# A change to a kernel

A Trainium2 kernel in raw Bass. Each change is traced through the code before it is run; then its result is given, and at the end why.

## The inputs

The reference program's inputs, by name, type and shape:

~~~text
x: float32 [4, 1024, 512]
ctx_1024: float32 [4, 64, 512]
fside_Bx16xSxS2_0: float32 [4, 16, 1024, 64]
L0_xattn_wq: float32 [512, 1024]
L0_xattn_bq: float32 [1024]
L0_xattn_wk: float32 [512, 1024]
L0_xattn_bk: float32 [1024]
L0_xattn_wv: float32 [512, 1024]
L0_xattn_bv: float32 [1024]
L0_xattn_wo: float32 [1024, 512]
L0_xattn_bo: float32 [512]
L0_xattn_ln_g: float32 [512]
L0_xattn_ln_b: float32 [512]
L1_xattn_ln1_g: float32 [512]
L1_xattn_ln1_b: float32 [512]
L1_xattn_ln2_g: float32 [512]
L1_xattn_ln2_b: float32 [512]
L1_xattn_ln3_g: float32 [512]
L1_xattn_ln3_b: float32 [512]
L1_xattn_a1_wq: float32 [512, 512]
L1_xattn_a1_wk: float32 [512, 512]
L1_xattn_a1_wv: float32 [512, 512]
L1_xattn_a1_wo: float32 [512, 512]
L1_xattn_a1_bo: float32 [512]
L1_xattn_a2_wq: float32 [512, 512]
L1_xattn_a2_wk: float32 [512, 512]
L1_xattn_a2_wv: float32 [512, 512]
L1_xattn_a2_wo: float32 [512, 512]
L1_xattn_a2_bo: float32 [512]
L1_xattn_ff_w1: float32 [512, 4096]
L1_xattn_ff_b1: float32 [4096]
L1_xattn_ff_w2: float32 [2048, 512]
L1_xattn_ff_b2: float32 [512]
L1_xattn_d_q1: float32 [1]
L1_xattn_d_k1: float32 [1]
L1_xattn_d_v1: float32 [1]
L1_xattn_d_w1: float32 [1]
L1_xattn_d_q2: float32 [1]
L1_xattn_d_k2: float32 [1]
L1_xattn_d_v2: float32 [1]
L1_xattn_d_w2: float32 [1]
~~~

## The kernel

This version passes the check below. Parts that the changes do not touch are left out, as marked.

~~~python
from contextlib import ExitStack
import concourse.bass as bass
from concourse import mybir
F32 = mybir.dt.float32
F32R = mybir.dt.float32r
BF16 = mybir.dt.bfloat16
FP16 = mybir.dt.float16
ALU = mybir.AluOpType
ACT = mybir.ActivationFunctionType
AX = mybir.AxisListType.X
P = 128
B, S, D = 4, 1024, 512
SC = 64
H = 16
DK0, DH = 64, 32
CH = 512
NC = S // CH
NT = CH // P
KT = D // P
PAIRS = H // 2
HG = H // 4
FF = 2048
FT = FF // P
KEYT = S // P
UNITS = HG * NT * 4
ROUND = 12582912.0
HALF = 1024.0
EPS0, EPS1 = 1e-6, 1e-5
Q_LOW, Q_HIGH = -128.0, 127.0
W_HIGH = 255.0
RAW, SPLIT = 2, 2
def weight_blocks():
    def whole(name, row, col):
        return (name, row, col, col + 256)
    blocks = [whole("k0", 0, 0), whole("k0", 0, 512), whole("v0", 0, 0), whole("v0", 0, 512),
              whole("k2", 0, 0), whole("v2", 0, 0)]
    for _ in range(NC):
        blocks += [whole("q0", 0, 0), whole("q0", 0, 512), whole("o0", 0, 0), whole("o0", 512, 0),
                   whole("q1", 0, 0), whole("k1", 0, 0), whole("v1", 0, 0)]
    for _ in range(NC):
        blocks += [whole("o1", 0, 0), whole("q2", 0, 0), whole("o2", 0, 0)]
        up = [("f1", 0, 256 * i, FF + 256 * i) for i in range(FF // 256)]
        down = [whole("f2", 512 * j, 0) for j in range(FF // 512)]
        blocks += up[0:4] + down[0:1] + up[4:6] + down[1:2] + up[6:8] + down[2:4]
    return blocks
BLOCKS = weight_blocks()
NBLK = len(BLOCKS)
A_BLK = 7
C_BLK = (NBLK - 6 - NC * A_BLK) // NC
FIRST_A = [6 + A_BLK * c for c in range(NC)]
LO_BY_DVE = (1, 2, 3, 4, 5, 6)
HI_BY_ACT = LO_BY_DVE + tuple(n + 4 for n in FIRST_A)
HI_NORM_DVE = (0, 1)
DOWN = (7, 10, 13, 14)
FIRST_C = [6 + NC * A_BLK + C_BLK * c for c in range(NC)]
def before(blocks, n):
    return n - sum(1 for i in blocks if i < n)
def bank_fills():
    fills = [("ctxT", 0), ("k0", 0, 1), ("k0", 1, 2), ("v0", 0, 3), ("k0T", 7), ("v0", 1, 4), ("k2", 5), ("v2", 6), ("k2T", 0)]
    for c in range(NC):
        fills += [("xT", c, k, k) for k in range(KT)]
        for m in range(PAIRS):
            fills += [("q0", c, m, m % 2), ("s0", c, m, 2 + m % 2), ("p0T", c, m, 4 + m % 2), ("c0", c, m, 6 + m % 2)]
        fills += [("o0", c, t, t) for t in range(NT)]
        fills += [("h1T", c, k, 4 + k) for k in range(KT)]
        fills += [("q1", c, m, m) for m in range(KT)]
        fills += [("k1", c, m, 4 + m) for m in range(KT)]
        fills += [("v1", c, t, t) for t in range(NT)]
    for c in range(NC):
        fills += [("s1", c, u, 2 * (u % 3)) for u in range(UNITS)]
        fills += [("p1T", c, u, 4 if u >= UNITS - 7 and u % 2 else 6) for u in range(UNITS)]
        fills += [("a1", c, g, 7) for g in range(HG)]
        fills += [("o1", c, t, t) for t in range(NT)]
        fills += [("h2T", c, k, 4 + k) for k in range(KT)]
        fills += [("q2", c, m, m) for m in range(KT)]
        for t in range(NT):
            fills += [("s2", c, t, 4 + 2 * (t % 2)), ("p2T", c, t, t % 2), ("a2", c, t, 2 + t % 2)]
        fills += [("o2", c, t, t) for t in range(NT)]
        fills += [("h3T", c, k, 4 + k) for k in range(KT)]
        for i in range(FT):
            fills += [("g", c, i, 4 + 2 * (i % 2)), ("a", c, i, 5 + 2 * (i % 2))]
        fills += [("f2", c, t, t) for t in range(NT)]
    place, count = {}, [0] * 8
    for *key, bank in fills:
        place[tuple(key)] = (bank, count[bank])
        count[bank] += 1
    return place, count
FILL, FILLS = bank_fills()
def tmp_order():
    order = []
    for c in range(NC):
        order += [("q0", c, m) for m in range(PAIRS)] + [("h1T", c, k) for k in range(KT)]
    for c in range(NC):
        for kind in ("a1", "h2T", "a2", "h3T"):
            order += [(kind, c, k) for k in range(4)]
    return {key: n for n, key in enumerate(order)}
TMP = tmp_order()
def norm_order():
    order = []
    for c in range(NC):
        for t in range(NT):
            order += [(2 * c, t), (2 * c + 1, t)]
    order += [(j, t) for j in range(2 * NC, 4 * NC) for t in range(NT)]
    return {key: n for n, key in enumerate(order)}
NORM = norm_order()
# ... lines 106 to 118 left out
BLOCK_END, PARTIALS = block_ends()
ORDER = {key: n for n, key in enumerate(FILL)}
EARLY = 2
N_CONST = 7 + 9 + 8
class Signal:
    def __init__(self, sem, per_batch, credit=0):
        self.sem, self.per_batch, self.credit = sem, per_batch, credit
    def at(self, b, k):
        assert k + self.credit >= 1
        return b * self.per_batch + (k + self.credit)
def build(nc, a, out):
    ctx = ExitStack()
    with ctx:
        def sb(name, shape, dt=F32):
            return ctx.enter_context(nc.sbuf_tensor(name, shape, dt))
        def sem(name):
            return ctx.enter_context(nc.semaphore(name))
        def signal(name, per_batch, credit=0):
            return Signal(sem(name), per_batch, credit)
        w_raw = [sb(f"w_raw{i}", [P, 4, 512]) for i in range(RAW)]
        w_hi = [sb(f"w_hi{i}", [P, 4, 512], F32R) for i in range(SPLIT)]
        w_lo = [sb(f"w_lo{i}", [P, 4, 512], F32R) for i in range(SPLIT)]
        x = sb("x", [P, NC * NT, D])
        q1 = sb("q1", [P, HG, S], BF16)
        k1 = sb("k1", [P, HG, S], BF16)
        v1 = sb("v1", [P, KEYT, D], BF16)
        ht_hi = sb("ht_hi", [P, KT, CH], F32R)
        ht_lo = sb("ht_lo", [P, KT, CH], F32R)
# ... lines 147 to 176 left out
        rr = [sb(f"row_scale{i}", [P, H]) for i in range(NT)]
        mx1 = sb("mx1", [P, 4])
        nb1 = sb("nb1", [P, 4])
        sum1 = sb("sum1", [P, 8])
        den1 = sb("den1", [P, 8])
        rec1 = sb("rec1", [P, 8])
        def scope(items):
            with ExitStack() as s:
                return [s.enter_context(nc.sbuf_tensor(n, sh, dt)) for n, sh, dt in items]
        _, z = scope([("pad_c0", [P, 2 * PAIRS, CH], F32), ("z", [P, NT, D], F32)])
        c0_hi, c0_lo, q0h0, q0h1, q0l0, q0l1, p0h0, p0h1, p0l0, p0l1, e00, e01, e02, e03, f0, f1 = scope(
            [("c0_hi", [P, PAIRS, CH], F32R), ("c0_lo", [P, PAIRS, CH], F32R)]
            + [(f"q0_{n}", [P, CH], F32R) for n in ("hi0", "hi1", "lo0", "lo1")]
            + [(f"p0_{n}", [P, CH], F32R) for n in ("hi0", "hi1", "lo0", "lo1")]
            + [(f"e0_{i}", [P, NT, 2, SC], F32) for i in range(4)]
# ... lines 192 to 194 left out
        NE, NH = 8, 4
# ... lines 196 to 206 left out
        (_, _, qt0, qt1) = scope([("pad_z", [P, NT, D], F32), ("pad_q2", [P, 12 * 1024 // 4], F32),
                                  ("qt0", [P, CH], F32), ("qt1", [P, CH], F32)])
        kv_tmp, qt = [kv_tmp0, kv_tmp1, kv_tmp2], [qt0, qt1]
        psum = ctx.enter_context(nc.psum_tensor("psum", [P, 8, 512], F32))
        waits_over = sem("waits_over")
        consts_loaded, consts_ready, ident_ready = sem("consts_loaded"), sem("consts_ready"), sem("ident_ready")
        raw_loaded = [signal(f"raw_loaded{i}", 32 * NBLK // RAW) for i in range(RAW)]
        w_split = signal("w_split", NBLK - len(LO_BY_DVE), 2)
        w_split_dve = signal("w_split_dve", len(LO_BY_DVE))
        w_hi_act = signal("w_hi_act", len(HI_BY_ACT))
        partial = signal("partial", PARTIALS, 1)
        w_hi_done = signal("w_hi_done", NBLK - len(HI_BY_ACT))
        ctx_loaded = signal("ctx_loaded", 16)
        x_loaded = [signal(f"x_loaded{c}", 16) for c in range(NC)]
        out_stored = [signal(f"out_stored{c}", 16, 16) for c in range(NC)]
        f_loaded = [signal(f"f_loaded{i}", 32 * NC * PAIRS // 2) for i in range(2)]
        filled = [signal(f"filled{i}", FILLS[i], 1) for i in range(8)]
        emptied = [signal(f"emptied{i}", FILLS[i], 1) for i in range(8)]
# ... lines 225 to 236 left out
        z_ready = signal("z_ready", NC * 3 * NT)
# ... lines 238 to 250 left out
        def bank(i):
            return psum[:, i, :]
        def wait_filled(eng, b, key):
            i, n = FILL[key]
            eng.wait_ge(filled[i].sem, filled[i].at(b, n + 1))
        def wait_emptied(eng, b, key):
            i, n = FILL[key]
            eng.wait_ge(emptied[i].sem, emptied[i].at(b, n + 1))
        def wait_block_split(eng, b, n):
            if n in LO_BY_DVE:
                eng.wait_ge(w_split_dve.sem, w_split_dve.at(b, LO_BY_DVE.index(n) + 1))
            else:
                eng.wait_ge(w_split.sem, w_split.at(b, before(LO_BY_DVE, n + 1)))
        def wait_block_used(eng, b, n):
            kind, *rest = BLOCK_END[n]
            back = 0 if n >= 0 else 1
            if kind == "partial":
                eng.wait_ge(partial.sem, partial.at(b, rest[0] + 1 - back * PARTIALS))
            else:
                i, m = FILL[BLOCK_END[n]]
                eng.wait_ge(filled[i].sem, filled[i].at(b, m + 1 - back * FILLS[i]))
        def wait_split(eng, b, key):
            eng.wait_ge(tmp_used.sem, tmp_used.at(b, TMP[key] + 1))
        def halves(row, c1, c2, w):
            src = a[w][row:row + 512]
            return [src[:, c1:c1 + 256].rearrange("(k p) n -> p k n", p=P),
                    src[:, c2:c2 + 256].rearrange("(k p) n -> p k n", p=P)]
        W_NAMES = {"q0": "L0_xattn_wq", "k0": "L0_xattn_wk", "v0": "L0_xattn_wv", "o0": "L0_xattn_wo",
                   "q1": "L1_xattn_a1_wq", "k1": "L1_xattn_a1_wk", "v1": "L1_xattn_a1_wv", "o1": "L1_xattn_a1_wo",
                   "q2": "L1_xattn_a2_wq", "k2": "L1_xattn_a2_wk", "v2": "L1_xattn_a2_wv", "o2": "L1_xattn_a2_wo",
                   "f1": "L1_xattn_ff_w1", "f2": "L1_xattn_ff_w2"}
        block = ctx.enter_context(nc.Block())
        @block.sync
        def _(sp):
            with sp.Fori(0, B) as b:
                def load_block(n):
                    wait_block_split(sp, b, n - RAW)
                    name, row, c1, c2 = BLOCKS[n]
                    for i, src in enumerate(halves(row, c1, c2, W_NAMES[name])):
                        sp.dma_start(w_raw[n % RAW][:, :, 256 * i:256 * i + 256], src).then_inc(raw_loaded[n % RAW].sem, 16)
                def load_bias(c, m):
                    n = c * PAIRS + m
                    if n >= 2:
                        wait_emptied(sp, b, ("s0", (n - 2) // PAIRS, (n - 2) % PAIRS))
                    for h in range(2):
                        src = a["fside"][bass.ds(b, 1), 2 * m + h, c * CH:(c + 1) * CH, :]
                        sp.dma_start(fbias[n % 2][:, :, h, :], src.rearrange("o (t p) s -> p (o t) s", p=P)
                                     ).then_inc(f_loaded[n % 2].sem, 16)
                def load_x(c):
                    sp.wait_ge(out_stored[c].sem, out_stored[c].at(b, 0))
                    sp.dma_start(x[:, c * NT:(c + 1) * NT, :],
                                 a["x"][bass.ds(b, 1), c * CH:(c + 1) * CH, :].rearrange("o (t p) d -> p (o t) d", p=P)
                                 ).then_inc(x_loaded[c].sem, 16)
                load_block(0)
                load_block(1)
                wait_block_used(sp, b, -2)
                sp.dma_start(ctx_sb[:], a["ctx"][bass.ds(b, 1)].rearrange("o s d -> (o s) d")).then_inc(ctx_loaded.sem, 16)
                load_x(0)
                for n in range(2, 6):
                    load_block(n)
                for c in range(NC):
                    n = FIRST_A[c]
                    load_block(n)
                    load_block(n + 1)
                    if c + 1 < NC:
                        load_x(c + 1)
                    for m in (0, 1, 2):
                        load_bias(c, m)
                    load_block(n + 2)
                    for m in (3, 4):
                        load_bias(c, m)
                    load_block(n + 3)
                    for m in (5, 6, 7):
                        load_bias(c, m)
                    for i in (4, 5, 6):
                        load_block(n + i)
                for n in range(FIRST_C[0], NBLK):
                    load_block(n)
            for c in range(NC):
                sp.wait_ge(out_stored[c].sem, 16 + 16 * B)
        @block.gpsimd
        def _(pool):
            pool.memset(ident[:], 0.0).then_inc(ident_ready, 1)
            pool.memset(mhalf[:], -0.5).then_inc(ident_ready, 1)
            pool.wait_ge(ident_ready, 2)
            pool.affine_select(out=ident[:], in_=ident[:], compare_op=ALU.not_equal, fill=1.0, base=0,
                               pattern=[[-1, P]], channel_multiplier=1).then_inc(ident_ready, 1)
            pool.sem_inc(w_split.sem, w_split.credit)
            with pool.Fori(0, B) as b:
                def split_hi(n):
                    pool.wait_ge(raw_loaded[n % RAW].sem, raw_loaded[n % RAW].at(b, 32 * (n // RAW + 1)))
                    wait_block_used(pool, b, n - SPLIT)
                    pool.sem_inc(waits_over, 1)
                    pool.tensor_scalar(w_hi[n % SPLIT][:], w_raw[n % RAW][:], 1.0, 0.0, ALU.mult, ALU.add
                                       ).then_inc(w_hi_done.sem, 1)
                def split_lo(n, k=slice(0, 4)):
                    if n in HI_BY_ACT:
                        pool.wait_ge(w_hi_act.sem, w_hi_act.at(b, HI_BY_ACT.index(n) + 1))
                        pool.sem_inc(waits_over, 1)
                    else:
                        pool.wait_ge(w_hi_done.sem, w_hi_done.at(b, before(HI_BY_ACT, n + 1)))
                    ins = pool.tensor_tensor(w_lo[n % SPLIT][:, k], w_raw[n % RAW][:, k], w_hi[n % SPLIT][:, k].bitcast(F32),
                                             ALU.subtract)
                    if k.stop == 4:
                        ins.then_inc(w_split.sem, 1)
                def split(n):
                    split_hi(n)
                    split_lo(n)
                def rsqrt(j, t):
                    pool.wait_ge(var_ready.sem, var_ready.at(b, NORM[j, t] + 1))
                    pool.tensor_tensor(rstd[:, t:t + 1], ve[:, t:t + 1], mhalf[:, t:t + 1], ALU.pow).then_inc(rstd_ready.sem, 1)
                def add_bias(c, bias):
                    xc = x[:, c * NT:(c + 1) * NT, :]
                    row = rows[bias][:].rearrange("p (o d) -> p o d", o=1).broadcast_to((P, NT, D))
                    pool.tensor_tensor(xc, xc, row, ALU.add).then_inc(bias_added.sem, 1)
                def wait_normalised(n):
                    pool.wait_ge(z_ready.sem, z_ready.at(b, n * NT))
                def scale_unit(c, u):
                    n = c * UNITS + u
                    pool.wait_ge(rec_ready.sem, rec_ready.at(b, n // 4 + 1))
                    if u >= NH:
                        wait_filled(pool, b, ("p1T", c, u - NH))
                    pool.sem_inc(waits_over, 1)
                    pool.tensor_scalar(w1[u % NH][:], e1[u % NE][:], rec1[:, u % 8:u % 8 + 1], HALF,
                                       ALU.mult, ALU.add).then_inc(w1_ready.sem, 1)
                split(0)
                for c in range(NC):
# ... lines 378 to 383 left out
                    for m in range(PAIRS):
                        n = c * PAIRS + m
                        pool.wait_ge(sum0_ready.sem, sum0_ready.at(b, n + 1))
                        pool.sem_inc(waits_over, 1)
                        e = e0[m % 4][:].rearrange("p t h s -> p (t h) s")
                        r = rr[m % 2][:, 0:2 * NT].rearrange("p (g o) -> p g o", o=1).broadcast_to((P, 2 * NT, SC))
                        pool.tensor_tensor(e, e, r, ALU.mult).then_inc(p0_ready.sem, 1)
                        if m in (2, 6):
                            split_hi(n0 + 2 + m // 4)
# ... lines 393 to 402 left out
                for c in range(NC):
# ... lines 404 to 417 left out
                    for t in range(NT):
                        pool.wait_ge(sum2_ready.sem, sum2_ready.at(b, c * NT + t + 1))
                        pool.sem_inc(waits_over, 1)
                        e = e2[t][:]
                        r = rr[t][:].rearrange("p (h o) -> p h o", o=1).broadcast_to((P, H, SC))
                        pool.tensor_tensor(e, e, r, ALU.mult).then_inc(scaled2.sem, 1)
                        pool.wait_ge(scaled2.sem, scaled2.at(b, c * NT + t + 1))
                        if t >= 2:
                            wait_filled(pool, b, ("p2T", c, t - 2))
                        pool.sem_inc(waits_over, 1)
                        pool.tensor_scalar(w2[t % 2][:], e.rearrange("p h s -> p (h s)"), 1.0, HALF, ALU.mult, ALU.add
                                           ).then_inc(w2_ready.sem, 1)
# ... lines 430 to 439 left out
        def _(act):
# ... lines 441 to 448 left out
                act.dma_start(delta[:, i:i + 1], a[n].partition_broadcast(P)).then_inc(consts_loaded, 16)
                n_const += 1
            assert n_const == N_CONST
            act.wait_ge(consts_ready, 1)
            act.sem_inc(out_stored[0].sem, 16)
            act.sem_inc(out_stored[1].sem, 16)
            with act.Fori(0, B) as b:
                def to_tmp(key, hi, view=lambda v: v, **kw):
                    n = TMP[key]
                    wait_filled(act, b, key)
                    act.wait_ge(tmp_used.sem, tmp_used.at(b, n + 1 - 2))
                    i = FILL[key][0]
                    if hi is not None:
                        act.activation(hi, view(bank(i)), ACT.Identity, **kw)
                    act.activation(tmp[n % 2][:], bank(i), ACT.Identity, **kw).then_inc(emptied[i].sem, 1)
                def norm_T(kind, c, g, bb):
                    for k in range(KT):
                        key = (kind, c, k)
                        to_tmp(key, None if k in HI_NORM_DVE else ht_hi[:, k, :], scale=cols[g][:, k:k + 1], bias=cols[bb][:, k:k + 1])
                def block_hi(n):
                    act.wait_ge(raw_loaded[n % RAW].sem, raw_loaded[n % RAW].at(b, 32 * (n // RAW + 1)))
                    wait_block_used(act, b, n - SPLIT)
                    act.activation(w_hi[n % SPLIT][:], w_raw[n % RAW][:], ACT.Copy).then_inc(w_hi_act.sem, 1)
                def to_rows(key, dst):
                    wait_filled(act, b, key)
                    i = FILL[key][0]
                    act.activation(dst, bank(i)[0:SC, :], ACT.Copy).then_inc(emptied[i].sem, 1)
                wait_filled(act, b, ("ctxT",))
                src = bank(0)[:, 0:KT * SC].rearrange("p (k s) -> p k s", s=SC)
                act.activation(ht_hi[:, :, 0:SC], src, ACT.Copy)
                act.activation(ht_hi[:, :, SC:2 * SC], src, ACT.Copy).then_inc(xhi_done.sem, 1)
                block_hi(1)
                block_hi(2)
# ... lines 482 to 488 left out
                for c in range(NC):
                    for k in range(KT):
                        wait_filled(act, b, ("xT", c, k))
                        act.activation(ht_hi[:, k, :], bank(k), ACT.Copy).then_inc(xhi_done.sem, 1)
                    for s in range(PAIRS + 5):
                        if s < PAIRS:
# ... lines 495 to 501 left out
                        if 0 <= m < PAIRS:
                            wait_filled(act, b, ("p0T", c, m))
                            act.activation(p0_hi[m % 2][:], bank(4 + m % 2), ACT.Copy).then_inc(phi_done.sem, 1)
                        m = s - 5
                        if 0 <= m < PAIRS:
                            wait_filled(act, b, ("c0", c, m))
                            act.activation(c0_hi[:, m, :], bank(6 + m % 2), ACT.Copy).then_inc(chi_done.sem, 1)
                    block_hi(FIRST_A[c] + 4)
                    norm_T("h1T", c, "L1_xattn_ln1_g", "L1_xattn_ln1_b")
                for c in range(NC):
# ... lines 512 to 541 left out
                        wait_filled(act, b, ("g", c, i))
                        g = FILL["g", c, i][0]
                        act.activation(gate[i % 2][:], bank(g), ACT.Gelu, bias=cols["L1_xattn_ff_b1"][:, FT + i:FT + i + 1]
                                       ).then_inc(emptied[g].sem, 1)
                    for t in range(NT):
                        wait_emptied(act, b, ("f2", c, t))
                    act.dma_start(out[bass.ds(b, 1), c * CH:(c + 1) * CH, :].rearrange("o (t p) d -> p (o t) d", p=P),
                                  x[:, c * NT:(c + 1) * NT, :]).then_inc(out_stored[c].sem, 16)
        @block.vector
        def _(dve):
            steps = [0]
            def link(ins):
                steps[0] += 1
                ins.then_inc(step, 1)
                return ins
            def landed():
                dve.wait_ge(step, steps[0])
            def restart():
                landed()
                dve.sem_clear(step)
                steps[0] = 0
# ... lines 563 to 574 left out
            dve.wait_ge(ident_ready, 3)
            dve.tensor_copy(ident16[:], ident[:])
            dve.tensor_scalar(nscale[:], scale[:], -1.0, None, ALU.mult).then_inc(consts_ready, 1)
            for s in [tmp_used] + emptied:
                dve.sem_inc(s.sem, s.credit)
            restart()
            with dve.Fori(0, B) as b:
                count = {"qt": 0}
                def emptied_bank(ins, key):
                    return ins.then_inc(emptied[FILL[key][0]].sem, 1)
                def lo_part(lo, v, hi):
                    return dve.tensor_tensor(lo, v, hi.bitcast(F32), ALU.subtract)
                def take_rest(key, hi, lo, view=lambda v: v):
                    wait_emptied(dve, b, key)
                    lo_part(lo, view(tmp[TMP[key] % 2][:]), hi).then_inc(tmp_used.sem, 1)
                def block_lo(n):
                    dve.wait_ge(w_hi_act.sem, w_hi_act.at(b, HI_BY_ACT.index(n) + 1))
                    lo_part(w_lo[n % SPLIT][:], w_raw[n % RAW][:], w_hi[n % SPLIT][:]).then_inc(w_split_dve.sem, 1)
                def quantise(key, width, inv_delta, write):
                    i = FILL[key][0]
                    wait_filled(dve, b, key)
                    t = qt[count["qt"] % 2][:, 0:width]
                    count["qt"] += 1
                    emptied_bank(dve.tensor_scalar(t, bank(i)[:, 0:width], inv_delta, ROUND, ALU.mult, ALU.add), key)
                    wait_emptied(dve, b, key)
                    link(dve.tensor_scalar(t, t, ROUND + Q_LOW, ROUND + Q_HIGH, ALU.max, ALU.min))
                    landed()
                    return write(t)
                def unround(dst, v):
                    return dve.tensor_scalar(dst, v, -ROUND, None, ALU.add)
# ... lines 605 to 640 left out
                def write_k2(t):
                    t = t.rearrange("p (m s) -> p m s", s=SC)
                    for h in range(4):
                        p = slice(32 * h, 32 * h + 32)
                        ins = unround(k2[p, :, SC * h:SC * h + SC], t[p])
                    return ins
                def write_v2(t):
                    t = t.rearrange("p (m h d) -> p m h d", h=2, d=DH)
                    for i, (p, _) in enumerate(parts):
                        ins = unround(v2[p, :, DH * i:DH * i + DH], t[p, :, i, :])
                    return ins
                quantise(("v2",), D, inv[:, 6:7], write_v2).then_inc(kv_ready.sem, 1)
                quantise(("k2T",), HG * SC, inv[:, 5:6], write_k2).then_inc(kv_ready.sem, 1)
                def residual(kind, c, t):
                    key = (kind, c, t)
                    xt = x[:, c * NT + t, :]
                    wait_filled(dve, b, key)
                    return dve.tensor_tensor(xt, bank(FILL[key][0]), xt, ALU.add)
                def variance(c, t, eps):
                    link(dve.bn_stats(stats[:, t, :], x[:, c * NT + t, :]))
                    landed()
                    link(dve.bn_aggr(mv[:, t, :], stats[:, t, :]))
                    landed()
                    dve.tensor_scalar(ve[:, t:t + 1], mv[:, t, 1:2], eps, None, ALU.add).then_inc(var_ready.sem, 1)
                def wait_rstd(j, t):
                    dve.wait_ge(rstd_ready.sem, rstd_ready.at(b, NORM[j, t] + 1))
                def wait_bias(j):
                    dve.wait_ge(bias_added.sem, bias_added.at(b, j + 1))
                def residual_variance(kind, c, t, eps):
                    emptied_bank(residual(kind, c, t), (kind, c, t))
                    wait_emptied(dve, b, (kind, c, t))
                    variance(c, t, eps)
                def normalise(c, j, t):
                    wait_rstd(j, t)
                    dve.tensor_scalar(z[:, t, :], x[:, c * NT + t, :], mv[:, t, 0:1], rstd[:, t:t + 1],
                                      ALU.subtract, ALU.mult).then_inc(z_ready.sem, 1)
                def residual_norm(kind, c, j, steps=range(NT + 1)):
                    for s in steps:
                        if s < NT:
                            residual_variance(kind, c, s, EPS1)
                        if s >= 1:
                            normalise(c, j, s - 1)
                def split_norm_T(kind, c):
                    for k in range(KT):
                        if k in HI_NORM_DVE:
                            wait_emptied(dve, b, (kind, c, k))
                            link(dve.tensor_copy(ht_hi[:, k, :], tmp[TMP[kind, c, k] % 2][:]))
                            landed()
                        take_rest((kind, c, k), ht_hi[:, k, :], ht_lo[:, k, :])
                for c in range(NC):
# ... lines 691 to 747 left out
                    for m in range(HG):
                        quantise(("q1", c, m), CH, inv[:, 0:1], lambda t: unround(q1[:, m, here], t)).then_inc(qkv1_ready.sem, 1)
                    for m in range(HG):
                        quantise(("k1", c, m), CH, inv[:, 1:2], lambda t: unround(k1[:, m, here], t)).then_inc(qkv1_ready.sem, 1)
                    for t in range(NT):
                        quantise(("v1", c, t), D, inv[:, 2:3], lambda v: unround(v1[:, c * NT + t, :], v)).then_inc(qkv1_ready.sem, 1)
                for c in range(NC):
                    for s in range(UNITS + 15):
# ... lines 756 to 768 left out
                        if 0 <= u < UNITS:
                            wait_filled(dve, b, ("s1", c, u))
                            i = FILL["s1", c, u][0]
                            dve.tensor_reduce(mx1[:, u % 4:u % 4 + 1], psum[:, i:i + 2, :].rearrange("p i n -> p (i n)"),
                                              AX, ALU.max).then_inc(maxed1.sem, 1)
                        g = (s - 6) // 4
                        if s >= 6 and (s - 6) % 4 == 0 and g < UNITS // 4:
# ... lines 776 to 786 left out
                    for m in range(HG):
                        quantise(("q2", c, m), CH, inv[:, 4:5], lambda t: unround(q2T[:, m, :], t)).then_inc(q2_ready.sem, 1)
                    for s in range(NT + 3):
                        if s < NT:
# ... lines 791 to 822 left out
                    for i in range(FT):
# ... lines 824 to 830 left out
                        if i % 4 == 0 and j >= 2:
                            wait_block_used(dve, b, FIRST_C[c] + DOWN[j - 2])
                        hi, lo = u_hi[j % 2][:, i % 4, :], u_lo[j % 2][:, i % 4, :]
                        link(dve.tensor_copy(hi, prod[i % 2][:]))
                        landed()
                        lo_part(lo, prod[i % 2][:], hi).then_inc(u_ready.sem, 1)
                    wait_bias(NC + 3 * c + 2)
                    for t in range(NT):
                        emptied_bank(residual("f2", c, t), ("f2", c, t))
                restart()
        @block.tensor
        def _(pe):
            pe.wait_ge(ident_ready, 3)
            pe.wait_ge(consts_ready, 1)
            for s in [partial] + filled:
                pe.sem_inc(s.sem, s.credit)
            with pe.Fori(0, B) as b:
                def wait_empty(key):
                    i, n = FILL[key]
                    pe.wait_ge(emptied[i].sem, emptied[i].at(b, n))
                def wait_bank(i, key):
                    n = sum(1 for k in FILL if FILL[k][0] == i and ORDER[k] < ORDER[key])
                    pe.wait_ge(emptied[i].sem, emptied[i].at(b, n))
                def done(ins, key):
                    return ins.then_inc(filled[FILL[key][0]].sem, 1)
                def wait_block(n):
                    wait_block_split(pe, b, n)
                def part(ins):
                    return ins.then_inc(partial.sem, 1)
                def three(o, s_hi, s_lo, m_hi, m_lo, first, last):
                    pe.matmul(o, s_hi, m_hi, start=first, stop=False)
                    pe.matmul(o, s_hi, m_lo, start=False, stop=False)
                    return pe.matmul(o, s_lo, m_hi, start=False, stop=last)
                def w_cols(n, k, cs):
                    return w_hi[n % SPLIT][:, k, cs], w_lo[n % SPLIT][:, k, cs]
                def feature_major(o, n, cs, width=CH, wait=lambda k: None):
                    for k in range(KT):
                        wait(k)
                        ins = three(o, *w_cols(n, k, cs), ht_hi[:, k, 0:width], ht_lo[:, k, 0:width], k == 0, k == KT - 1)
                    return ins
                def token_major(o, n, t, hi, lo, k0=0, first=True, last=True, wait=lambda k: None, ks=range(4)):
                    q = slice(t * P, t * P + P)
                    for k in ks:
                        wait(k)
                        ins = three(o, hi[:, k0 + k, q], lo[:, k0 + k, q], *w_cols(n, k, slice(0, 512)),
                                    first and k == 0, last and k == 3)
                    return ins
                count = {"z": 0}
                def transposes(kind, c, t, row):
                    for k in range(KT):
                        key = (kind, c, k)
                        if t == 0:
                            wait_empty(key)
                        ins = pe.transpose(bank(FILL[key][0])[:, t * P:t * P + P], row[:, k * P:k * P + P], ident[:])
                        if t == NT - 1:
                            done(ins, key)
                def norm_T(kind, c, t):
                    count["z"] += 1
                    pe.wait_ge(z_ready.sem, z_ready.at(b, count["z"]))
                    transposes(kind, c, t, z[:, t, :])
                def when_split(kind, c, first):
                    return (lambda k: wait_split(pe, b, (kind, c, k))) if first else (lambda k: None)
                pe.wait_ge(ctx_loaded.sem, ctx_loaded.at(b, 16))
                wait_empty(("ctxT",))
                pe.sem_inc(waits_over, 1)
                for k in range(KT):
                    ins = pe.transpose(bank(0)[:, k * SC:k * SC + SC], ctx_sb[:, k * P:k * P + P], ident[0:SC, 0:SC])
                done(ins, ("ctxT",))
                wait_emptied(pe, b, ("ctxT",))
                def context_product(n, key):
                    wait_block(n)
                    wait_empty(key)
                    done(token_major(bank(FILL[key][0]), n, 0, ht_hi, ht_lo), key)
                def transpose_keys(key, rows_of, n_tiles):
                    wait_empty(key)
                    pe.sem_inc(waits_over, 1)
                    for m in range(n_tiles):
                        ins = pe.transpose(bank(FILL[key][0])[:, m * SC:m * SC + SC], rows_of(m), ident[0:SC, 0:SC])
                    done(ins, key)
# ... lines 910 to 919 left out
                for c in range(NC):
# ... lines 921 to 926 left out
                    for s in range(PAIRS + 5):
                        if s < PAIRS:
# ... lines 929 to 931 left out
                            wait_empty(key)
                            split = (lambda k: wait_emptied(pe, b, ("xT", c, k))) if s == 0 else (lambda k: None)
                            done(feature_major(bank(s % 2), n0 + s // 4, slice(s % 4 * P, s % 4 * P + P), wait=split), key)
                        m = s - 1
# ... lines 936 to 968 left out
                    for s in range(NT + 2):
                        if s < NT:
# ... lines 971 to 973 left out
                            for half in range(s < EARLY, 2):
                                split = (lambda k: wait_emptied(pe, b, ("c0", c, 4 * half + k))) if s == 0 else (lambda k: None)
                                if s == 0:
                                    wait_block(n0 + 2 + half)
# ... lines 978 to 981 left out
                    for i, kind in enumerate(("q1", "k1")):
                        wait_block(n0 + 4 + i)
                        for m in range(HG):
                            key = (kind, c, m)
                            wait_empty(key)
                            done(feature_major(bank(FILL[key][0]), n0 + 4 + i, slice(m * P, m * P + P),
                                               wait=when_split("h1T", c, i == 0 and m == 0)), key)
                    wait_block(n0 + 6)
                    for t in range(NT):
# ... lines 991 to 993 left out
                for c in range(NC):
# ... lines 995 to 997 left out
                    for s in range(UNITS + 13):
# ... lines 999 to 1032 left out
                        if s >= UNITS + 4 and (s - UNITS) % 3 == 1 and (s - UNITS - 4) // 3 < EARLY:
                            t = (s - UNITS - 4) // 3
                            if t == 0:
                                wait_emptied(pe, b, ("s1", c, UNITS - 1))
                                wait_block(FIRST_C[c])
                                wait_split(pe, b, ("a1", c, KT - 2))
                            wait_empty(("o1", c, t))
# ... lines 1040 to 1096 left out
                    def up(n, i8):
                        wait_block(n)
                        for i2 in range(2):
                            i = 2 * i8 + i2
                            for kind, at in (("g", 256), ("a", 0)):
                                key = (kind, c, i)
                                wait_empty(key)
                                done(feature_major(bank(FILL[key][0]), n, slice(at + i2 * P, at + i2 * P + P),
                                               wait=when_split("h3T", c, i == 0 and kind == "g")), key)
                    def down(n, j):
                        wait_block(n)
                        pe.wait_ge(u_ready.sem, u_ready.at(b, c * FT + 4 * j + 4))
                        for t in range(NT):
                            if j == 0:
                                wait_empty(("f2", c, t))
                            ins = token_major(bank(t), n, t, u_hi[j % 2], u_lo[j % 2], 0, j == 0, j == 3)
                            if j == 3:
                                done(ins, ("f2", c, t))
                        if j < 3:
                            part(ins)
# ... lines 1117 to 1121 left out
NAMES = ["x", "ctx_1024", "fside_Bx16xSxS2_0", "L0_xattn_wq", "L0_xattn_bq", "L0_xattn_wk", "L0_xattn_bk", "L0_xattn_wv",
# ... lines 1123 to 1128 left out
SHORT = {"ctx_1024": "ctx", "fside_Bx16xSxS2_0": "fside"}
def kernel(**inputs):
# ... lines 1131 to 1135 left out
    for name in NAMES:
        v = np.ascontiguousarray(inputs[name])
        arrays[f"in_{name}"] = v
        aps[SHORT.get(name, name)] = nc.dram_tensor(f"in_{name}", v.shape, mybir.dt.from_np(v.dtype), kind="ExternalInput").ap()
    out = nc.dram_tensor("out", (B, S, D), F32, kind="ExternalOutput").ap()
# ... lines 1141 to 1143 left out
~~~

## The check

Each version is built for the chip and then run in the instruction-level simulator with its race detector on. The run must end, and the outputs must be finite and agree with the reference within bounds. A version can fail by a data race, a semaphore race, a deadlock, NaN or inf, wrong values, a read of memory that it has not written, or a refusal by the build. The simulator fills memory that was never written with NaN and refuses most reads of bytes that still belong to an earlier tile.

## Change 1, to the kernel above

~~~diff
--- before.py
+++ after.py
@@ -28,7 +28,7 @@
 EPS0, EPS1 = 1e-6, 1e-5
 Q_LOW, Q_HIGH = -128.0, 127.0
 W_HIGH = 255.0
-RAW, SPLIT = 2, 2
+RAW, SPLIT = 2, 3
 def weight_blocks():
     def whole(name, row, col):
         return (name, row, col, col + 256)
@@ -49,10 +49,22 @@
 C_BLK = (NBLK - 6 - NC * A_BLK) // NC
 FIRST_A = [6 + A_BLK * c for c in range(NC)]
 LO_BY_DVE = (1, 2, 3, 4, 5, 6)
-HI_BY_ACT = LO_BY_DVE + tuple(n + 4 for n in FIRST_A)
+HI_BY_ACT = LO_BY_DVE + (FIRST_A[0] + 4,)
 HI_NORM_DVE = (0, 1)
 DOWN = (7, 10, 13, 14)
 FIRST_C = [6 + NC * A_BLK + C_BLK * c for c in range(NC)]
+FIRSTS = list(range(0, FIRST_A[0] + A_BLK)) + list(range(FIRST_C[0], FIRST_C[1]))
+KEPT = {BLOCKS[n]: r for r, n in enumerate(FIRSTS)}
+assert len(KEPT) == len(FIRSTS) and all(k in KEPT for k in BLOCKS)
+THREE = FIRST_C[1]
+def is_raw(b, n):
+    return b == 0 and n in FIRSTS
+def slot_of(g):
+    return g % 2 if g < THREE else (2, 1, 0)[(g - THREE) % 3]
+def slot_before(g):
+    return max((p for p in range(max(0, g - 4), g) if slot_of(p) == slot_of(g)), default=None)
+def loads_into(g):
+    return sum(1 for p in range(g + 1) if slot_of(p) == slot_of(g) and not is_raw(*divmod(p, NBLK)))
 def before(blocks, n):
     return n - sum(1 for i in blocks if i < n)
 def bank_fills():
@@ -135,9 +147,14 @@
             return ctx.enter_context(nc.semaphore(name))
         def signal(name, per_batch, credit=0):
             return Signal(sem(name), per_batch, credit)
-        w_raw = [sb(f"w_raw{i}", [P, 4, 512]) for i in range(RAW)]
-        w_hi = [sb(f"w_hi{i}", [P, 4, 512], F32R) for i in range(SPLIT)]
-        w_lo = [sb(f"w_lo{i}", [P, 4, 512], F32R) for i in range(SPLIT)]
+        def scope(items):
+            with ExitStack() as s:
+                return [s.enter_context(nc.sbuf_tensor(n, sh, dt)) for n, sh, dt in items]
+        kept = nc.dram_tensor("kept", (len(FIRSTS), 2, P, 2048), F32, kind="Internal").ap()
+        w_raw = scope([(f"w_raw{i}", [P, 4, 512], F32) for i in range(RAW)])
+        w_two = [sb("w_hi2", [P, 4, 512], F32R), sb("w_lo2", [P, 4, 512], F32R)]
+        w_hi = [sb(f"w_hi{i}", [P, 4, 512], F32R) for i in range(2)] + w_two[0:1]
+        w_lo = [sb(f"w_lo{i}", [P, 4, 512], F32R) for i in range(2)] + w_two[1:2]
         x = sb("x", [P, NC * NT, D])
         q1 = sb("q1", [P, HG, S], BF16)
         k1 = sb("k1", [P, HG, S], BF16)
@@ -180,9 +197,6 @@
         sum1 = sb("sum1", [P, 8])
         den1 = sb("den1", [P, 8])
         rec1 = sb("rec1", [P, 8])
-        def scope(items):
-            with ExitStack() as s:
-                return [s.enter_context(nc.sbuf_tensor(n, sh, dt)) for n, sh, dt in items]
         _, z = scope([("pad_c0", [P, 2 * PAIRS, CH], F32), ("z", [P, NT, D], F32)])
         c0_hi, c0_lo, q0h0, q0h1, q0l0, q0l1, p0h0, p0h1, p0l0, p0l1, e00, e01, e02, e03, f0, f1 = scope(
             [("c0_hi", [P, PAIRS, CH], F32R), ("c0_lo", [P, PAIRS, CH], F32R)]
@@ -210,12 +224,14 @@
         psum = ctx.enter_context(nc.psum_tensor("psum", [P, 8, 512], F32))
         waits_over = sem("waits_over")
         consts_loaded, consts_ready, ident_ready = sem("consts_loaded"), sem("consts_ready"), sem("ident_ready")
-        raw_loaded = [signal(f"raw_loaded{i}", 32 * NBLK // RAW) for i in range(RAW)]
-        w_split = signal("w_split", NBLK - len(LO_BY_DVE), 2)
-        w_split_dve = signal("w_split_dve", len(LO_BY_DVE))
-        w_hi_act = signal("w_hi_act", len(HI_BY_ACT))
+        raw_loaded = [signal(f"raw_loaded{i}", 0) for i in range(RAW)]
+        w_kept = sem("w_kept")
+        w_loaded = [sem(f"w_loaded{i}") for i in range(SPLIT)]
+        w_split = signal("w_split", 0)
+        w_split_dve = signal("w_split_dve", 0)
+        w_hi_act = signal("w_hi_act", 0)
         partial = signal("partial", PARTIALS, 1)
-        w_hi_done = signal("w_hi_done", NBLK - len(HI_BY_ACT))
+        w_hi_done = signal("w_hi_done", 0)
         ctx_loaded = signal("ctx_loaded", 16)
         x_loaded = [signal(f"x_loaded{c}", 16) for c in range(NC)]
         out_stored = [signal(f"out_stored{c}", 16, 16) for c in range(NC)]
@@ -257,10 +273,12 @@
             i, n = FILL[key]
             eng.wait_ge(emptied[i].sem, emptied[i].at(b, n + 1))
         def wait_block_split(eng, b, n):
-            if n in LO_BY_DVE:
-                eng.wait_ge(w_split_dve.sem, w_split_dve.at(b, LO_BY_DVE.index(n) + 1))
+            if not is_raw(b, n):
+                eng.wait_ge(w_loaded[slot_of(b * NBLK + n)], 32 * loads_into(b * NBLK + n))
+            elif n in LO_BY_DVE:
+                eng.wait_ge(w_split_dve.sem, w_split_dve.at(0, LO_BY_DVE.index(n) + 1))
             else:
-                eng.wait_ge(w_split.sem, w_split.at(b, before(LO_BY_DVE, n + 1)))
+                eng.wait_ge(w_split.sem, w_split.at(0, before(LO_BY_DVE, FIRSTS.index(n) + 1)))
         def wait_block_used(eng, b, n):
             kind, *rest = BLOCK_END[n]
             back = 0 if n >= 0 else 1
@@ -269,6 +287,14 @@
             else:
                 i, m = FILL[BLOCK_END[n]]
                 eng.wait_ge(filled[i].sem, filled[i].at(b, m + 1 - back * FILLS[i]))
+        def wait_slot_free(eng, b, n):
+            g = slot_before(b * NBLK + n)
+            if g is not None:
+                if is_raw(*divmod(g, NBLK)):
+                    eng.wait_ge(w_kept, 32 * (FIRSTS.index(g) + 1))
+                wait_block_used(eng, *divmod(g, NBLK))
+        def w_of(b, n):
+            return slot_of(b * NBLK + n)
         def wait_split(eng, b, key):
             eng.wait_ge(tmp_used.sem, tmp_used.at(b, TMP[key] + 1))
         def halves(row, c1, c2, w):
@@ -282,29 +308,46 @@
         block = ctx.enter_context(nc.Block())
         @block.sync
         def _(sp):
-            with sp.Fori(0, B) as b:
+            for b in range(B):
+                def keep_block(r):
+                    n = FIRSTS[r]
+                    wait_block_split(sp, 0, n)
+                    for i, part in enumerate((w_hi, w_lo)):
+                        sp.dma_start(kept[r, i], part[w_of(0, n)][:].bitcast(F32).rearrange("p k n -> p (k n)")).then_inc(w_kept, 16)
                 def load_block(n):
-                    wait_block_split(sp, b, n - RAW)
-                    name, row, c1, c2 = BLOCKS[n]
-                    for i, src in enumerate(halves(row, c1, c2, W_NAMES[name])):
-                        sp.dma_start(w_raw[n % RAW][:, :, 256 * i:256 * i + 256], src).then_inc(raw_loaded[n % RAW].sem, 16)
+                    if is_raw(b, n):
+                        r = FIRSTS.index(n)
+                        if r >= RAW:
+                            keep_block(r - RAW)
+                        name, row, c1, c2 = BLOCKS[n]
+                        for i, src in enumerate(halves(row, c1, c2, W_NAMES[name])):
+                            sp.dma_start(w_raw[r % RAW][:, :, 256 * i:256 * i + 256], src).then_inc(raw_loaded[r % RAW].sem, 16)
+                        return
+                    if b == 0 and n == THREE:
+                        for r in range(len(FIRSTS) - RAW, len(FIRSTS)):
+                            keep_block(r)
+                    r = KEPT[BLOCKS[n]]
+                    sp.wait_ge(w_kept, 32 * (r + 1))
+                    wait_slot_free(sp, b, n)
+                    for i, part in enumerate((w_hi, w_lo)):
+                        sp.dma_start(part[w_of(b, n)][:].bitcast(F32).rearrange("p k n -> p (k n)"), kept[r, i]).then_inc(w_loaded[w_of(b, n)], 16)
                 def load_bias(c, m):
                     n = c * PAIRS + m
                     if n >= 2:
                         wait_emptied(sp, b, ("s0", (n - 2) // PAIRS, (n - 2) % PAIRS))
                     for h in range(2):
-                        src = a["fside"][bass.ds(b, 1), 2 * m + h, c * CH:(c + 1) * CH, :]
+                        src = a["fside"][b:b + 1, 2 * m + h, c * CH:(c + 1) * CH, :]
                         sp.dma_start(fbias[n % 2][:, :, h, :], src.rearrange("o (t p) s -> p (o t) s", p=P)
                                      ).then_inc(f_loaded[n % 2].sem, 16)
                 def load_x(c):
                     sp.wait_ge(out_stored[c].sem, out_stored[c].at(b, 0))
                     sp.dma_start(x[:, c * NT:(c + 1) * NT, :],
-                                 a["x"][bass.ds(b, 1), c * CH:(c + 1) * CH, :].rearrange("o (t p) d -> p (o t) d", p=P)
+                                 a["x"][b:b + 1, c * CH:(c + 1) * CH, :].rearrange("o (t p) d -> p (o t) d", p=P)
                                  ).then_inc(x_loaded[c].sem, 16)
                 load_block(0)
                 load_block(1)
                 wait_block_used(sp, b, -2)
-                sp.dma_start(ctx_sb[:], a["ctx"][bass.ds(b, 1)].rearrange("o s d -> (o s) d")).then_inc(ctx_loaded.sem, 16)
+                sp.dma_start(ctx_sb[:], a["ctx"][b:b + 1].rearrange("o s d -> (o s) d")).then_inc(ctx_loaded.sem, 16)
                 load_x(0)
                 for n in range(2, 6):
                     load_block(n)
@@ -335,21 +378,26 @@
             pool.wait_ge(ident_ready, 2)
             pool.affine_select(out=ident[:], in_=ident[:], compare_op=ALU.not_equal, fill=1.0, base=0,
                                pattern=[[-1, P]], channel_multiplier=1).then_inc(ident_ready, 1)
-            pool.sem_inc(w_split.sem, w_split.credit)
-            with pool.Fori(0, B) as b:
+            for b in range(B):
                 def split_hi(n):
-                    pool.wait_ge(raw_loaded[n % RAW].sem, raw_loaded[n % RAW].at(b, 32 * (n // RAW + 1)))
-                    wait_block_used(pool, b, n - SPLIT)
+                    if not is_raw(b, n):
+                        return
+                    r = FIRSTS.index(n)
+                    pool.wait_ge(raw_loaded[r % RAW].sem, 32 * (r // RAW + 1))
+                    wait_slot_free(pool, b, n)
                     pool.sem_inc(waits_over, 1)
-                    pool.tensor_scalar(w_hi[n % SPLIT][:], w_raw[n % RAW][:], 1.0, 0.0, ALU.mult, ALU.add
+                    pool.tensor_scalar(w_hi[w_of(b, n)][:], w_raw[r % RAW][:], 1.0, 0.0, ALU.mult, ALU.add
                                        ).then_inc(w_hi_done.sem, 1)
                 def split_lo(n, k=slice(0, 4)):
+                    if not is_raw(b, n):
+                        return
+                    r = FIRSTS.index(n)
                     if n in HI_BY_ACT:
-                        pool.wait_ge(w_hi_act.sem, w_hi_act.at(b, HI_BY_ACT.index(n) + 1))
+                        pool.wait_ge(w_hi_act.sem, w_hi_act.at(0, HI_BY_ACT.index(n) + 1))
                         pool.sem_inc(waits_over, 1)
                     else:
-                        pool.wait_ge(w_hi_done.sem, w_hi_done.at(b, before(HI_BY_ACT, n + 1)))
-                    ins = pool.tensor_tensor(w_lo[n % SPLIT][:, k], w_raw[n % RAW][:, k], w_hi[n % SPLIT][:, k].bitcast(F32),
+                        pool.wait_ge(w_hi_done.sem, w_hi_done.at(0, before(HI_BY_ACT, FIRSTS.index(n) + 1)))
+                    ins = pool.tensor_tensor(w_lo[w_of(b, n)][:, k], w_raw[r % RAW][:, k], w_hi[w_of(b, n)][:, k].bitcast(F32),
                                              ALU.subtract)
                     if k.stop == 4:
                         ins.then_inc(w_split.sem, 1)
@@ -452,7 +500,7 @@
             act.wait_ge(consts_ready, 1)
             act.sem_inc(out_stored[0].sem, 16)
             act.sem_inc(out_stored[1].sem, 16)
-            with act.Fori(0, B) as b:
+            for b in range(B):
                 def to_tmp(key, hi, view=lambda v: v, **kw):
                     n = TMP[key]
                     wait_filled(act, b, key)
@@ -466,9 +514,12 @@
                         key = (kind, c, k)
                         to_tmp(key, None if k in HI_NORM_DVE else ht_hi[:, k, :], scale=cols[g][:, k:k + 1], bias=cols[bb][:, k:k + 1])
                 def block_hi(n):
-                    act.wait_ge(raw_loaded[n % RAW].sem, raw_loaded[n % RAW].at(b, 32 * (n // RAW + 1)))
-                    wait_block_used(act, b, n - SPLIT)
-                    act.activation(w_hi[n % SPLIT][:], w_raw[n % RAW][:], ACT.Copy).then_inc(w_hi_act.sem, 1)
+                    if not is_raw(b, n):
+                        return
+                    r = FIRSTS.index(n)
+                    act.wait_ge(raw_loaded[r % RAW].sem, 32 * (r // RAW + 1))
+                    wait_slot_free(act, b, n)
+                    act.activation(w_hi[w_of(b, n)][:], w_raw[r % RAW][:], ACT.Copy).then_inc(w_hi_act.sem, 1)
                 def to_rows(key, dst):
                     wait_filled(act, b, key)
                     i = FILL[key][0]
@@ -545,7 +596,7 @@
                                        ).then_inc(emptied[g].sem, 1)
                     for t in range(NT):
                         wait_emptied(act, b, ("f2", c, t))
-                    act.dma_start(out[bass.ds(b, 1), c * CH:(c + 1) * CH, :].rearrange("o (t p) d -> p (o t) d", p=P),
+                    act.dma_start(out[b:b + 1, c * CH:(c + 1) * CH, :].rearrange("o (t p) d -> p (o t) d", p=P),
                                   x[:, c * NT:(c + 1) * NT, :]).then_inc(out_stored[c].sem, 16)
         @block.vector
         def _(dve):
@@ -578,7 +629,7 @@
             for s in [tmp_used] + emptied:
                 dve.sem_inc(s.sem, s.credit)
             restart()
-            with dve.Fori(0, B) as b:
+            for b in range(B):
                 count = {"qt": 0}
                 def emptied_bank(ins, key):
                     return ins.then_inc(emptied[FILL[key][0]].sem, 1)
@@ -588,8 +639,11 @@
                     wait_emptied(dve, b, key)
                     lo_part(lo, view(tmp[TMP[key] % 2][:]), hi).then_inc(tmp_used.sem, 1)
                 def block_lo(n):
-                    dve.wait_ge(w_hi_act.sem, w_hi_act.at(b, HI_BY_ACT.index(n) + 1))
-                    lo_part(w_lo[n % SPLIT][:], w_raw[n % RAW][:], w_hi[n % SPLIT][:]).then_inc(w_split_dve.sem, 1)
+                    if not is_raw(b, n):
+                        return
+                    r, i = FIRSTS.index(n), w_of(b, n)
+                    dve.wait_ge(w_hi_act.sem, w_hi_act.at(0, HI_BY_ACT.index(n) + 1))
+                    lo_part(w_lo[i][:], w_raw[r % RAW][:], w_hi[i][:]).then_inc(w_split_dve.sem, 1)
                 def quantise(key, width, inv_delta, write):
                     i = FILL[key][0]
                     wait_filled(dve, b, key)
@@ -840,11 +894,12 @@
                 restart()
         @block.tensor
         def _(pe):
+            count = {"z": 0}
             pe.wait_ge(ident_ready, 3)
             pe.wait_ge(consts_ready, 1)
             for s in [partial] + filled:
                 pe.sem_inc(s.sem, s.credit)
-            with pe.Fori(0, B) as b:
+            for b in range(B):
                 def wait_empty(key):
                     i, n = FILL[key]
                     pe.wait_ge(emptied[i].sem, emptied[i].at(b, n))
@@ -862,7 +917,7 @@
                     pe.matmul(o, s_hi, m_lo, start=False, stop=False)
                     return pe.matmul(o, s_lo, m_hi, start=False, stop=last)
                 def w_cols(n, k, cs):
-                    return w_hi[n % SPLIT][:, k, cs], w_lo[n % SPLIT][:, k, cs]
+                    return w_hi[w_of(b, n)][:, k, cs], w_lo[w_of(b, n)][:, k, cs]
                 def feature_major(o, n, cs, width=CH, wait=lambda k: None):
                     for k in range(KT):
                         wait(k)
@@ -875,7 +930,6 @@
                         ins = three(o, hi[:, k0 + k, q], lo[:, k0 + k, q], *w_cols(n, k, slice(0, 512)),
                                     first and k == 0, last and k == 3)
                     return ins
-                count = {"z": 0}
                 def transposes(kind, c, t, row):
                     for k in range(KT):
                         key = (kind, c, k)
@@ -886,7 +940,7 @@
                             done(ins, key)
                 def norm_T(kind, c, t):
                     count["z"] += 1
-                    pe.wait_ge(z_ready.sem, z_ready.at(b, count["z"]))
+                    pe.wait_ge(z_ready.sem, count["z"])
                     transposes(kind, c, t, z[:, t, :])
                 def when_split(kind, c, first):
                     return (lambda k: wait_split(pe, b, (kind, c, k))) if first else (lambda k: None)
~~~

### Trace

1. The diff, hunk by hunk.
 - Constants: SPLIT becomes 3, and `HI_BY_ACT` loses block 17. New: `FIRSTS`, `KEPT`, `THREE`, `is_raw`, `slot_of`, `slot_before`, `loads_into`.
 - Allocation: DRAM tensor `kept`; `w_raw` moves into a closed `scope`; `w_hi2` and `w_lo2` are added; `scope` moves up.
 - Semaphores: `w_kept` and `w_loaded[3]` are new. Five signals get per_batch 0, and the `w_split` credit goes.
 - Waits: `wait_block_split` is rewritten; `wait_slot_free` and `w_of` are added.
 - Sync queue: a Python loop over b, `keep_block`, a new `load_block`, and plain slices for `bass.ds`.
 - Pool, Act, DVE: splits return early when the block is not raw; slots come from `w_of`.
 - PE: `w_cols` uses `w_of`; the z count spans all batches.

2. Numbers. The start list has 6 blocks and each A group has 7 (q0, q0, o0, o0, q1, k1, v1). Each C group has 3 + 4 + 1 + 2 + 1 + 2 + 2 = 15. NBLK = 6 + 14 + 30 = 50, `FIRST_A` = [6, 13], `FIRST_C` = [20, 35]. `FIRSTS` is 0..12 then 20..34, 28 entries, and THREE = 35. The 28 tuples of that set are distinct and every tuple in `BLOCKS` is among them, so the assert holds.

3. Does `w_hi2` damage `w_raw`? The scope closes before `w_two` is allocated, so 8 KiB `w_hi2` falls on `w_raw0` and `w_lo2` on `w_raw1`. Slot 2 first appears at g = 35. Before that load, `for r in range(len(FIRSTS) - RAW, len(FIRSTS))` runs `keep_block(26)` and `keep_block(27)`, each waiting for the split that is the last reader of its raw buffer. The overlay adds no bytes, and the overwrite is ordered.

4. Slot reuse. For g < 35 the slot is g % 2, as before. At 35, 36, 37, 38 the slots are 2, 1, 0, 2. `slot_before(35)` is None, `slot_before(36)` = 33, `slot_before(37)` = 34, `slot_before(38)` = 35. A loader waits through `wait_block_used` for the earlier block, and for `w_kept` if that block was raw, so kept data is not overwritten while being read out. `BLOCK_END` comes from `block_ends`, partly left out, so its values cannot be checked.

5. Split counts. Raw r uses `raw_loaded[r % 2]` at 32·(r // 2 + 1), for example block 20: r = 13, value 224. Raw loads into buffer 1 are r = 1, 3, ..., 13, seven of them, hence 224. The wait for Pool's `w_split` for block 0 is `before(LO_BY_DVE, 1)` = 1, and for block 7 it is 8 − 6 = 2. With credit 0, `at(0, 1)` = 1. Act's index for block 10 is 6, value 7. These agree with the increments. `w_hi_done` for block 20 is `before(HI_BY_ACT, 14)` = 14 − 7 = 7, matching raw blocks 0, 7, 8, 9, 11, 12, 20.

6. z count. It was reset per batch against `per_batch` 24. Now it runs on across four batches with no batch offset, reaching the same numbers.

7. `w_kept`, the first trips on the sync queue. Raw loads r = 0 and r = 1 keep nothing. Raw r = 2 runs `keep_block(0)`, r = 3 runs `keep_block(1)`. For blocks 0..12, r equals n. Loading block 12 runs `keep_block(10)`. The blocks kept by then are 0..10, and two DMAs of 16 each make at most 11 · 32 = 352.

8. Can later increments meet an earlier wait on `w_kept`? Act's `block_hi(2)` waits for 32, meaning block 0 kept. `keep_block(1)` needs only `w_split_dve` ≥ 1, which follows Act's earlier `block_hi(1)`, so both keeps may be in flight. The Trainium skill's DMA page says a shared semaphore with two DMAs in flight does not tell which data landed, and that completion is not FIFO per issuing engine. Whether 32 could include part of block 1's increments is left as a doubt here. Whether the check reports two DMAs of one queue in this way is not shown by the code.

9. Do the repeated A blocks get what they wait for? Block 13 is not raw; `r = KEPT[BLOCKS[13]]` = 6 and `sp.wait_ge(w_kept, 32 * (r + 1))` asks for 224 ≤ 352. Block 14 asks 256, 15 asks 288, 16 asks 320, and 17 (q1, r = 10) asks 352. All can be reached.

10. Block 18 is `k1`, the tuple of block 11, so r = 11 and the wait is 32 · 12 = 384. Who issues `keep_block(11)`? Only `load_block` calls `keep_block`: with `r - RAW` on a raw load, or at n == THREE. r − 2 = 11 means r = 13, which is block 20. The printed order on the queue is `for i in (4, 5, 6): load_block(n + i)` for c = 1, which is blocks 17, 18, 19, and only afterwards `for n in range(FIRST_C[0], NBLK)`. Block 20 therefore comes behind block 18 on the same queue.

11. Could another engine raise `w_kept`? Its only `.then_inc(w_kept, 16)` is in `keep_block`, inside the sync block. The sync queue therefore stands at 384 with a maximum of 352, waiting for DMAs that it has itself yet to issue. Block 19 would ask 416 and fail likewise. No credit is added to `w_kept`, and the flush at n == 35 is further back still.

12. Follow the consequence. PE's `wait_block(n0 + 5)` for c = 1 is block 18, slot 0. `loads_into(18)` counts non-raw even blocks 14, 16, 18, so the value is 96; only 64 arrive. PE stops before the `k1` product of the second chunk, then Act and DVE starve. This is independent of timing.

13. Weighing. The overlay of `w_raw` closes, and so do the split counts. One fault stands, the self-wait at block 18, certain on every schedule; beside it there is the doubt about the `w_kept` wait in batch 0 (step 8). The certain fault ranks first: the run is expected to hang in batch 0, with the semaphore race as the main alternative.

Verdict before the run: it deadlocks (chance of passing: 3 in 100).

### Result

The version deadlocked.

~~~text
DeadlockException: Deadlock detected!
simulate(): machine quiescent with 7 timeline(s) still parked — deadlock:
  Core 0: SP waits for an instruction of its own.
  Core 0: SP is stuck at I-141 (EventSemaphore, just before kernel.py:333): w_kept (Sem106) is 352 and must be >= 384. SP I-194 (DMACopy, kernel.py:316) would add 16, but comes 37 instructions after this wait, on the same engine; 33 more instructions would add to it.
  Core 0: PE is stuck at I-17154 (EventSemaphore, just before kernel.py:916): w_loaded1 (Sem108) is 0 and must be >= 32. SP I-142 (DMACopy, kernel.py:333) would add 16, but comes 1 instruction after I-141, where SP is stuck; 117 more instructions would add to it.
  Core 0: PL is stuck at I-1192 (EventSemaphore, just before kernel.py:438): sum0_ready (Sem146) is 8 and must be >= 9. DVE I-8798 (Reciprocal, kernel.py:778) would add 1, but comes 17 instructions after I-8767, where DVE is stuck; 55 more instructions would add to it.
  Core 0: ACT is stuck at I-4167 (EventSemaphore, just before kernel.py:510): filled0 (Sem122) is 12 and must be >= 13. PE I-17169 (Matmult, kernel.py:918) would add 1, but comes 12 instructions after I-17154, where PE is stuck; 284 more instructions would add to it.
  Core 0: DVE is stuck at I-8767 (TensorTensor, kernel.py:637): emptied0 (Sem130) is 12 and must be >= 13. ACT I-4169 (Activation, kernel.py:511) would add 1, but comes 2 instructions after I-4167, where ACT is stuck; 284 more instructions would add to it.
~~~

## Trying a fix

SP stops on `w_kept` at 352, needing 384; the next increment, I-194, is 37 instructions behind it on SP. Steps 10 and 11 name this missing `keep_block(11)`, but PE's line shows `w_loaded1` still 0, so block 13 never loaded. Its `wait_slot_free` finds `slot_before(13)` = 11, a raw block, and asks 32 · 12 = 384. Blocks 14 and 19 would need 416. The change keeps block r at raw load r + 2, the last two at `THREE`, and r = 13 is block 20. Before a batch-0 reload every earlier raw block must be kept, once only; doing this in `load_block` covers slot and source waits and the flush at `THREE`. The same semaphore also mixes keeps in flight (step 8), so each keep must first wait for its predecessors' count.

~~~diff
--- before.py
+++ after.py
@@ -309,22 +309,27 @@
         @block.sync
         def _(sp):
+            stored = [0]
             for b in range(B):
                 def keep_block(r):
                     n = FIRSTS[r]
                     wait_block_split(sp, 0, n)
+                    if r:
+                        sp.wait_ge(w_kept, 32 * r)
                     for i, part in enumerate((w_hi, w_lo)):
                         sp.dma_start(kept[r, i], part[w_of(0, n)][:].bitcast(F32).rearrange("p k n -> p (k n)")).then_inc(w_kept, 16)
+                def keep_up_to(end):
+                    while stored[0] < end:
+                        keep_block(stored[0])
+                        stored[0] += 1
                 def load_block(n):
                     if is_raw(b, n):
                         r = FIRSTS.index(n)
-                        if r >= RAW:
-                            keep_block(r - RAW)
+                        keep_up_to(r - RAW + 1)
                         name, row, c1, c2 = BLOCKS[n]
                         for i, src in enumerate(halves(row, c1, c2, W_NAMES[name])):
                             sp.dma_start(w_raw[r % RAW][:, :, 256 * i:256 * i + 256], src).then_inc(raw_loaded[r % RAW].sem, 16)
                         return
-                    if b == 0 and n == THREE:
-                        for r in range(len(FIRSTS) - RAW, len(FIRSTS)):
-                            keep_block(r)
+                    if b == 0:
+                        keep_up_to(sum(1 for f in FIRSTS if f < n))
                     r = KEPT[BLOCKS[n]]
                     sp.wait_ge(w_kept, 32 * (r + 1))
~~~

Block 13 now keeps 11 and 12 first, reaching 416; blocks 20 and 21 keep nothing again, and block 35 completes all 28. Splits 11 and 12 depend only on raw loads already issued. Waiting for 32 · r orders each keep's increments after those an earlier wait counted. No tile is added. The remaining risk is a hidden second fault: the overlay, the slot turnover at 35, or an order in batches 1 to 3 that the dropped splits used to supply. Chance of passing: 77 in 100.

The patched version passed the check.

The run confirms that block 13's loads can now be issued and that the order in batches 1 to 3 holds in the simulator; the patched version was not run on a chip. The patch cures the wait. `sp.wait_ge(w_kept, 32 * r)`, untested alone, gives up the overlap of neighbouring keeps; keeping block 12 already before block 13 is earlier than needed, since only block 14 first asks for it. "Depend only on raw loads" is false: split 11 also waits for `keep_block(9)` and block 9's use, and split 12 for `keep_block(10)` and block 10's use.

## Why change 1 failed

The rule is in the code: a queue cannot pass a wait that only its own later instruction satisfies. Before the change, `load_block` waited only through `wait_block_split(sp, b, n - RAW)`, for splits made by Pool or DVE from loads already issued; no wait of the sync queue counted its own stores of weights. The hang page of the Trainium skill lists unsatisfiable semaphore waits as a hang cause, so a chip would hang too (not run).

The trace in hindsight. The forecast of a hang in batch 0 was right. It was reached at the wrong wait, though by the right mechanism.

Step 9, "All can be reached", checks only the first wait. Step 4 had named the second, but its value for block 13 was never formed; blocks 14 to 17 are never loaded.

Step 12, "only 64 arrive", is false: no kept load is issued. "PE stops before the `k1` product" is false: it waits for block 13, a `q0` block. Step 13's "self-wait at block 18" is the same slip.

Step 4 left `BLOCK_END` open. Step 8's doubt about the shared semaphore left out Act's wait on `raw_loaded[0]` ahead of its wait for 32: that one counts the raw load of block 2, which the sync queue issues behind `keep_block(0)` on the same 16 DMA engines, so the increments of `keep_block(0)` have landed by then. The first run executed that wait and both keeps and ended in the deadlock, not in a semaphore race, so the check did not report it there. In the patched version no two blocks' keeps are in flight together, since each keep waits until all earlier ones have landed.

To carry over. When a queue waits for increments that only its own instructions make, form the value of every such wait, the slot-reuse waits included, and compare it with the increments of the instructions that stand before it in that queue. Start at the first load that takes the new path and go on through the later ones: here the waits of blocks 14 and 19 would still have been out of reach if only block 13's wait had been met by keeping block 11 at block 13 and again nothing before block 20.
